# A change to a kernel

A Trainium2 kernel in Tile. Each change is traced through the code before it is run; then its result is given, and at the end why.

## The inputs

From the reference program:

~~~python
kernel_name = 'mk_gnn_resnorm_d1_gnn_r8_6c7342'
_drawn_inputs = setup_inputs
def setup_inputs(seed: int=0):
    np.random.seed(seed)
    _w = jnp.asarray
    def _rec_inputs():
        import jax
        import jax.numpy as jnp
        _gk = jax.random.key(seed)
        x = -0.0005121 + 1.001 * jax.random.normal(jax.random.fold_in(_gk, 1), (12500, 64), jnp.float32)
        _s = jax.random.randint(jax.random.fold_in(_gk, 2), (100000,), 0, 12500, jnp.int32)
        _d = jax.random.randint(jax.random.fold_in(_gk, 3), (100000,), 0, 12500, jnp.int32)
        _loop = jnp.arange(12500, dtype=jnp.int32)
        src = jnp.concatenate([_s, _d, _loop])
        dst = jnp.concatenate([_d, _s, _loop])
        _o = jnp.argsort(dst, stable=True)
        src = src[_o]
        dst = dst[_o]
        edge_attr_32 = 0.000216709 + 1.00012 * jax.random.normal(jax.random.fold_in(_gk, 12), (212500, 32), jnp.float32)
        return (x, src, dst, edge_attr_32)
    x, src, dst, edge_attr_32 = _rec_inputs()
    def _L0_gnn_setup():
        import jax, jax.numpy as jnp
        import numpy as np
        N_NODES = 6250
        N_EDGES = 100000
        D_NODE = 64
        D_EDGE = 32
        D_HID = 128
        def _mlp(x, W1, b1, W2, b2):
            return jax.nn.relu(x @ W1 + b1) @ W2 + b2
        key = jax.random.key(seed)
        ks = jax.random.split(key, 12)
        inp = {'nodes': jax.random.normal(ks[0], (N_NODES, D_NODE), dtype=jnp.float32), 'row': jax.random.randint(ks[1], (N_EDGES,), 0, N_NODES, dtype=jnp.int32), 'col': jax.random.randint(ks[2], (N_EDGES,), 0, N_NODES, dtype=jnp.int32), 'edge_features': jax.random.normal(ks[3], (N_EDGES, D_EDGE), dtype=jnp.float32)}
        d_in_msg = 2 * D_NODE + D_EDGE
        inp['mW1'] = jax.random.normal(ks[4], (d_in_msg, D_HID), dtype=jnp.float32) / np.sqrt(d_in_msg)
        inp['mb1'] = jnp.zeros((D_HID,), dtype=jnp.float32)
        inp['mW2'] = jax.random.normal(ks[5], (D_HID, D_NODE), dtype=jnp.float32) / np.sqrt(D_HID)
        inp['mb2'] = jnp.zeros((D_NODE,), dtype=jnp.float32)
        d_in_upd = 2 * D_NODE
        inp['uW1'] = jax.random.normal(ks[6], (d_in_upd, D_HID), dtype=jnp.float32) / np.sqrt(d_in_upd)
        inp['ub1'] = jnp.zeros((D_HID,), dtype=jnp.float32)
        inp['uW2'] = jax.random.normal(ks[7], (D_HID, D_NODE), dtype=jnp.float32) / np.sqrt(D_HID)
        inp['ub2'] = jnp.zeros((D_NODE,), dtype=jnp.float32)
        return inp
    _L0_gnn_all = _L0_gnn_setup()
    _L0_gnn_in = {k: v for k, v in _L0_gnn_all.items() if k in ('mW1', 'mb1', 'mW2', 'mb2', 'uW1', 'ub1', 'uW2', 'ub2')}
    del _L0_gnn_all
    return {'x': x, 'src': src, 'dst': dst, 'edge_attr_32': edge_attr_32, 'L0_gnn_mW1': _L0_gnn_in['mW1'], 'L0_gnn_mb1': _L0_gnn_in['mb1'], 'L0_gnn_mW2': _L0_gnn_in['mW2'], 'L0_gnn_mb2': _L0_gnn_in['mb2'], 'L0_gnn_uW1': _L0_gnn_in['uW1'], 'L0_gnn_ub1': _L0_gnn_in['ub1'], 'L0_gnn_uW2': _L0_gnn_in['uW2'], 'L0_gnn_ub2': _L0_gnn_in['ub2']}
def setup_inputs(seed=0):
    import zlib
    import numpy as np
    out = dict(_drawn_inputs(seed))
    spreads = {'L0_gnn_mb1': (0.0, 0.1),
     'L0_gnn_mb2': (0.0, 0.1),
     'L0_gnn_ub1': (0.0, 0.437),
     'L0_gnn_ub2': (0.0, 0.358)}
    factors = {}
    for name, (base, spread) in spreads.items():
        noise = np.random.default_rng([zlib.crc32(name.encode()), seed]).standard_normal(out[name].shape)
        drawn = base * np.exp(spread * noise) if base else spread * noise
        out[name] = jnp.asarray(drawn.astype(out[name].dtype))
    for name, factor in factors.items():
        out[name] = (out[name] * factor).astype(out[name].dtype)
    return out
~~~

## The kernel

This version passes the check below. Parts that the changes do not touch are left out, as marked.

~~~python
from contextlib import ExitStack
import numpy as np
import concourse.bass as bass
import concourse.tile as tile
from concourse import mybir
from concourse.masks import make_identity
from concourse._compat import with_exitstack
F32 = mybir.dt.float32
BF16 = mybir.dt.bfloat16
I32 = mybir.dt.int32
AF = mybir.ActivationFunctionType
ALU = mybir.AluOpType
ET = mybir.EngineType
PSUM = bass.MemoryType.PSUM
DRAM = bass.MemoryType.DRAM
P = 128
N = 12500
E = 212500
D = 64
DE = 32
H = 128
EPS = 1e-5
W = 32
# ... lines 24 to 55 stand in the diff
@with_exitstack
def ordered(ctx: ExitStack, tc: tile.TileContext, a, ok):
    nc = tc.nc
    x, out = a["x"], a["out"]
    const = ctx.enter_context(tc.tile_pool(name="const", bufs=1))
# ... lines 61 to 157 stand in the diff
    nc.scalar.dma_start(b2, a["mb2"][:, None])
    u1s = const.tile([D, H], F32, name="u1s")
    nc.scalar.dma_start(u1s, a["uW1"][D:, :])
    ux = const.tile([D + 1, H], F32, name="ux")
    nc.scalar.dma_start(ux[1 : D + 1, :], a["uW1"][:D, :])
    ub1 = const.tile([H, 1], F32, name="ub1")
# ... lines 164 to 172 stand in the diff
    wc = const.tile([H, H], F32, name="wc")
# ... lines 174 to 225 stand in the diff
        return t, c, sum(tiles_of(g))
    def window(g):
        if g >= G:
            return
        if g % SB == 0:
            n = min(SB, G - g)
            _, v = nc.values_load_multi_w_load_instructions(
                start_i[0:1, g : g + n], engines=[ET.SP, ET.DVE], min_val=0, max_val=N - 1,
                skip_runtime_bounds_check_because="they were clamped to the nodes on the chip",
# ... lines 235 to 253 stand in the diff
        pre = prp.tile([P, TG, H], F32, name="pre")
# ... lines 255 to 282 stand in the diff
        nc.vector.tensor_tensor(agg[:, at], sg[:, :W], agg[:, at], ALU.add)
        nc.vector.tensor_tensor(xc[0:1, at], sg[0:1, W:], xc[0:1, at], ALU.add)
    def update(base, p, n):
        rows, q = slice(base, base + p * n), p * n
        def load():
            xin = up.tile([P, 4, D], F32, name="xin")
            nc.sync.dma_start(xin[:p, :n], x[rows, :].rearrange("(p n) d -> p n d", p=p))
            return xin
        def first(xin):
            u_ps = ups.tile([H, CH], F32, name="u_ps")
            nc.tensor.matmul(u_ps[:, :q], wc, agg[:, rows], start=True, stop=False)
# ... lines 294 to 307 stand in the diff
            mv = up.tile([P, 4, nc.vector.BN_AGGR_DIM], F32, name="mv")
            for k in range(n):
                nc.vector.bn_stats(stats[:p, k], y[:p, k])
                nc.vector.bn_aggr(mv[:p, k], stats[:p, k])
            rstd = up.tile([P, 4], F32, name="rstd")
            nc.scalar.activation(rstd[:p, :n], mv[:p, :n, 1], AF.Sqrt, bias=eps[:p])
            return y, mv, rstd
        def third(ymr):
            y, mv, rstd = ymr
            nc.vector.reciprocal(rstd[:p, :n], rstd[:p, :n])
            o = up.tile([P, 4, D], F32, name="o")
            for k in range(n):
                nc.vector.tensor_scalar(
                    o[:p, k], y[:p, k], mv[:p, k, 0:1], rstd[:p, k : k + 1],
                    ALU.subtract, ALU.mult,
# ... lines 323 to 329 stand in the diff
        if not now and waiting and waiting[0][0] <= g:
            steps = waiting.pop(0)[1]
            now = [steps[0](), *steps[1:]]
        elif now:
            got = now[1](now[0])
# ... lines 335 to 352 stand in the diff
            step_update(g - 2)
            add(g - 2, sg)
    while now or waiting:
        step_update(G)
R = 4
FULL = E // (P * R)
TAIL = E - FULL * R * P
LOAD = 8
NEAR = 3
ROWS = (N + P + P - 1) // P * P
SUMS = H + 1
CHUNKS = [(c * P * R, P, R) for c in range(N // (P * R))]
REST = N - len(CHUNKS) * P * R
CHUNKS.append((N - REST, REST // 2, 2))
assert REST % 2 == 0 and REST // 2 <= P and 0 < TAIL < P
@with_exitstack
def unordered(ctx: ExitStack, tc: tile.TileContext, a):
    nc = tc.nc
    x, out, src, dst = a["x"], a["out"], a["src"], a["dst_cols"]
    mW1, mb1, uW1 = a["mW1"], a["mb1"], a["uW1"]
    const = ctx.enter_context(tc.tile_pool(name="zconst", bufs=1))
    dram = ctx.enter_context(tc.tile_pool(name="zdram", bufs=1, space=DRAM))
    NF = FULL * R
    src_sb = const.tile([P, NF + 1], I32, name="zsrc_sb")
    nc.sync.dma_start(src_sb, src)
    dst_sb = const.tile([P, NF + 1], I32, name="zdst_sb")
    nc.scalar.dma_start(dst_sb, dst[:, : NF + 1])
    w1ab = const.tile([D + 1, 2, H], F32, name="w1ab")
    nc.sync.dma_start(w1ab[:D], mW1[0 : 2 * D, :].rearrange("(s k) h -> k s h", s=2))
    nc.vector.memset(w1ab[D : D + 1, 0, :], 0.0)
    nc.sync.dma_start(w1ab[D : D + 1, 1, :], mb1[None, :])
    w1c = const.tile([DE, H], F32, name="w1c")
    nc.sync.dma_start(w1c, mW1[2 * D :, :])
    w2 = const.tile([H, D], F32, name="w2")
    nc.sync.dma_start(w2, a["mW2"])
    b2 = const.tile([1, D], F32, name="zb2")
    nc.sync.dma_start(b2, a["mb2"][None, :])
    u1 = const.tile([D, 2, H], F32, name="u1")
    nc.sync.dma_start(u1, uW1.rearrange("(s k) h -> k s h", s=2))
    u1b = const.tile([H, 1], F32, name="u1b")
    nc.sync.dma_start(u1b, a["ub1"][:, None])
    u2 = const.tile([H, D], F32, name="zu2")
    nc.sync.dma_start(u2, a["uW2"])
    u2b = const.tile([1, D], F32, name="zu2b")
    nc.sync.dma_start(u2b, a["ub2"][None, :])
    xT_sb = const.tile([D + 1, N], F32, name="xT_sb")
    nc.vector.memset(xT_sb[D : D + 1, :], 1.0)
    nc.scalar.dma_start(xT_sb[:D, :], a["xT"])
    ident = const.tile([P, P], F32, name="zident")
    make_identity(nc, ident)
    ones = const.tile([P, P], F32, name="zones")
    nc.vector.memset(ones, 1.0)
    eps = const.tile([P, 1], F32, name="zeps")
    nc.vector.memset(eps, EPS)
    before = const.tile([P, P], F32, name="before")
    nc.gpsimd.affine_select(
        before, ones, pattern=[[-1, P]], base=0, channel_multiplier=1,
        compare_op=ALU.is_gt, fill=0.0,
    )
    spare = const.tile([P, 1], F32, name="spare")
    nc.gpsimd.iota(spare, pattern=[[0, 1]], base=N, channel_multiplier=1,
                   allow_small_or_imprecise_dtypes=True)
    dst_f = const.tile([P, NF + 1], F32, name="zdst_f")
    away = const.tile([P, NF + 1], F32, name="away")
    nc.vector.tensor_copy(dst_f, dst_sb)
    nc.vector.tensor_scalar(away, dst_f, -1.0, spare, ALU.mult, ALU.add)
    tables = [dram.tile([ROWS, SUMS], F32, name=f"sums{r}") for r in range(R)]
    per = ROWS // P
    part = per // 3
    assert part * 3 == per
    with tc.tile_pool(name="zero", bufs=1) as zp:
        zero = zp.tile([P, part * SUMS], F32, name="zzero")
        nc.vector.memset(zero, 0.0)
        for t in tables:
            flat = t.rearrange("(p a) w -> p (a w)", p=P)
            for k in range(3):
                nc.sync.dma_start(flat[:, k * part * SUMS : (k + 1) * part * SUMS], zero)
    by_src = dram.tile([N, H], F32, name="by_src")
    by_dst = dram.tile([N, H], F32, name="zby_dst")
    with tc.tile_pool(name="nodes", bufs=3) as np_, tc.tile_pool(
        name="znodes_ps", bufs=2, space=PSUM
    ) as nps:
        for base, p, n in CHUNKS:
            s = np_.tile([P, R, H], F32, name="za")
            d = np_.tile([P, R, H], F32, name="zb")
            ps = nps.tile([P, R, 2, H], F32, name="zps")
            for k in range(n):
                nc.tensor.matmul(
                    ps[:p, k].rearrange("p s h -> p (s h)"), xT_sb[:, base + k : base + p * n : n],
                    w1ab.rearrange("k s h -> k (s h)"), start=True, stop=True,
                )
            nc.vector.tensor_copy(s[:p, :n], ps[:p, :n, 0, :])
            nc.scalar.activation(d[:p, :n], ps[:p, :n, 1, :], AF.Copy)
            rows = slice(base, base + p * n)
            nc.sync.dma_start(by_src[rows, :].rearrange("(p n) h -> p n h", p=p), s[:p, :n])
            nc.scalar.dma_start(by_dst[rows, :].rearrange("(p n) h -> p n h", p=p), d[:p, :n])
    with tc.tile_pool(name="zef", bufs=3) as efp, tc.tile_pool(
        name="zgather", bufs=NEAR + 2
    ) as gp, tc.tile_pool(name="zedge", bufs=3) as ep, tc.tile_pool(
        name="zedge_ps", bufs=2, space=PSUM
    ) as eps_:
        ef_tiles = {}
        gathered = {}
        span = LOAD * R * P
        def load(b):
            c0, c1 = b * span, min(E, (b + 1) * span)
            if c0 < c1:
                t = efp.tile([DE, span], F32, name="ef_t")
                nc.sync.dma_start(t[:, : c1 - c0], a["efT"][:, c0:c1])
# ... lines 462 to 464 left out
        def gather(g):
            m, p = tiles(g)
            s = gp.tile([P, R, H], F32, name="zs")
            d = gp.tile([P, R, H], F32, name="zd")
            for j in range(m):
                t = g * R + j
                for o, table, idx in ((s, by_src, src_sb), (d, by_dst, dst_sb)):
                    nc.gpsimd.indirect_dma_start(
                        out=o[:p, j, :], out_offset=None, in_=table[:, :],
                        in_offset=bass.IndirectOffsetOnAxis(ap=idx[:p, t : t + 1], axis=0),
                    )
            gathered[g] = s, d
        def edges(g):
            m, p = tiles(g)
            t0 = g * R
            row = eps_.tile([P, R, P], F32, name="row")
            same = ep.tile([P, R, P], F32, name="same")
            sums = ep.tile([P, R, SUMS], F32, name="sums")
            earlier = ep.tile([P, R], F32, name="earlier")
            unused = ep.tile([P, P], F32, name="unused")
            rows_to = ep.tile([P, R], I32, name="rows_to")
            go = ep.tile([P, R], F32, name="go")
            for j in range(m):
                nc.tensor.transpose(
                    row[:p, j, :p], dst_f[:p, t0 + j : t0 + j + 1].to_broadcast([p, p]),
                    ident[:p, :p],
                )
            for j in range(m):
                col = dst_f[:p, t0 + j : t0 + j + 1]
                nc.vector.scalar_tensor_tensor(
                    same[:p, j, :p], row[:p, j, :p], col, ones[:p, :p],
                    op0=ALU.is_equal, op1=ALU.mult, accum_out=sums[:p, j, H:SUMS],
                )
                nc.vector.scalar_tensor_tensor(
                    unused[:p, :p], row[:p, j, :p], col, before[:p, :p],
                    op0=ALU.is_equal, op1=ALU.mult, accum_out=earlier[:p, j : j + 1],
                )
            nc.vector.scalar_tensor_tensor(
                go[:p, :m], earlier[:p, :m], 0.0, away[:p, t0 : t0 + m],
                op0=ALU.is_gt, op1=ALU.mult,
            )
            nc.vector.tensor_tensor(rows_to[:p, :m], go[:p, :m], dst_f[:p, t0 : t0 + m], ALU.add)
# ... lines 507 to 511 left out
            s, d = gathered.pop(g)
            pre = ep.tile([P, R, H], F32, name="zpre")
            nc.vector.tensor_tensor(pre[:p, :m], hp[:p, :m], s[:p, :m], ALU.add)
            nc.vector.tensor_tensor(pre[:p, :m], pre[:p, :m], d[:p, :m], ALU.add)
            h = ep.tile([P, R, H], F32, name="zh")
            nc.scalar.activation(h[:p, :m], pre[:p, :m], AF.Relu)
# ... lines 518 to 520 left out
            nc.scalar.activation(sums[:p, :m, :H], sp[:p, :m], AF.Copy)
            for j in range(m):
                nc.gpsimd.indirect_dma_start(
                    out=tables[j][:, :],
                    out_offset=bass.IndirectOffsetOnAxis(ap=rows_to[:p, j : j + 1], axis=0),
                    in_=sums[:p, j, :], in_offset=None, compute_op=ALU.add,
# ... lines 527 to 529 left out
        for g in range(NEAR):
            gather(g)
        for g in range(FULL + 1):
            if g % LOAD == 0:
                load(g // LOAD + 2)
            if g + NEAR <= FULL:
                gather(g + NEAR)
            edges(g)
    with tc.tile_pool(name="zupd", bufs=2) as up, tc.tile_pool(
        name="zupd_in", bufs=2
    ) as ip, tc.tile_pool(name="zupd_ps", bufs=2, space=PSUM) as ups, tc.tile_pool(
        name="zupd_ps1", bufs=1, space=PSUM
    ) as ups1:
        for base, p, n in CHUNKS:
            rows = slice(base, base + p * n)
            q = p * n
            tab = ip.tile([P, R, R, SUMS], F32, name="tab")
            for r in range(R):
                eng = nc.sync if r % 2 else nc.scalar
                eng.dma_start(
                    tab[:p, r, :n], tables[r][rows, :].rearrange("(p n) w -> p n w", p=p)
                )
            xin = ip.tile([P, R, D], F32, name="zxin")
            nc.sync.dma_start(xin[:p, :n], x[rows, :].rearrange("(p n) d -> p n d", p=p))
            nc.vector.tensor_tensor(tab[:p, 0, :n], tab[:p, 0, :n], tab[:p, 1, :n], ALU.add)
            nc.vector.tensor_tensor(tab[:p, 2, :n], tab[:p, 2, :n], tab[:p, 3, :n], ALU.add)
            nc.vector.tensor_tensor(tab[:p, 0, :n], tab[:p, 0, :n], tab[:p, 2, :n], ALU.add)
            hT_ps = ups.tile([H, P * R], F32, name="hT_ps")
            cT_ps = ups1.tile([1, P * R], F32, name="cT_ps")
            for k in range(n):
                nc.tensor.transpose(hT_ps[:, k * p : (k + 1) * p], tab[:p, 0, k, :H], ident[:p, :p])
                nc.tensor.transpose(cT_ps[:, k * p : (k + 1) * p], tab[:p, 0, k, H:SUMS],
                                    ident[:p, :p])
            hT = up.tile([H, P * R], F32, name="hT")
            nc.scalar.activation(hT[:, :q], hT_ps[:, :q], AF.Copy)
            cT = up.tile([1, P * R], F32, name="cT")
            nc.vector.tensor_copy(cT[:, :q], cT_ps[:, :q])
            ag_ps = ups1.tile([D, P * R], F32, name="ag_ps")
            nc.tensor.matmul(ag_ps[:, :q], w2, hT[:, :q], start=True, stop=False)
            nc.tensor.matmul(ag_ps[:, :q], b2, cT[:, :q], start=False, stop=True)
            ag = up.tile([D, P * R], F32, name="ag")
            nc.vector.tensor_copy(ag[:, :q], ag_ps[:, :q])
            xk = up.tile([D, P * R], F32, name="xk")
            for k in range(n):
                nc.vector.tensor_copy(xk[:, k * p : (k + 1) * p],
                                      xT_sb[:D, base + k : base + q : n])
            u_ps = ups.tile([H, P * R], F32, name="zu_ps")
            nc.tensor.matmul(u_ps[:, :q], u1[:, 0, :], xk[:, :q], start=True, stop=False)
            nc.tensor.matmul(u_ps[:, :q], u1[:, 1, :], ag[:, :q], start=False, stop=True)
            u = up.tile([H, P * R], F32, name="zu")
            nc.scalar.activation(u[:, :q], u_ps[:, :q], AF.Relu, bias=u1b)
            o_ps = ups.tile([P, R, D], F32, name="o_ps")
            for k in range(n):
                nc.tensor.matmul(o_ps[:p, k], u[:, k * p : (k + 1) * p], u2,
                                 start=True, stop=False)
                nc.tensor.matmul(o_ps[:p, k], ones[:1, :p], u2b, start=False, stop=True)
            y = up.tile([P, R, D], F32, name="zy")
            nc.vector.tensor_tensor(y[:p, :n], o_ps[:p, :n], xin[:p, :n], ALU.add)
            stats = up.tile([P, R, nc.vector.BN_STATS_DIM], F32, name="zstats")
            mv = up.tile([P, R, nc.vector.BN_AGGR_DIM], F32, name="zmv")
            for k in range(n):
                nc.vector.bn_stats(stats[:p, k], y[:p, k])
                nc.vector.bn_aggr(mv[:p, k], stats[:p, k])
            rstd = up.tile([P, R], F32, name="zrstd")
            nc.scalar.activation(rstd[:p, :n], mv[:p, :n, 1], AF.Sqrt, bias=eps[:p])
            nc.vector.reciprocal(rstd[:p, :n], rstd[:p, :n])
            o = up.tile([P, R, D], F32, name="zo")
            for k in range(n):
                nc.vector.tensor_scalar(
                    o[:p, k], y[:p, k], mv[:p, k, 0:1], rstd[:p, k : k + 1],
                    ALU.subtract, ALU.mult,
                )
            nc.sync.dma_start(out[rows, :].rearrange("(p n) d -> p n d", p=p), o[:p, :n])
@with_exitstack
def gnn_layer(ctx: ExitStack, tc: tile.TileContext, a):
    nc = tc.nc
    flag = ctx.enter_context(tc.tile_pool(name="flag", bufs=1))
    ok = flag.tile([1, 1], I32, name="ok")
    with tc.manual_schedule():
        ordered(tc, a, ok)
    good = nc.values_load(ok[0:1, 0:1], min_val=0, max_val=1,
                          skip_runtime_bounds_check_because="a comparison's result")
    with tc.If(good == 0):
        with tc.manual_schedule():
            unordered(tc, a)
def kernel(**inputs):
    import concourse.bacc as bacc
    from concourse.bass_utils import run_bass_kernel_spmd
    v = {k.removeprefix("L0_gnn_"): np.asarray(a) for k, a in inputs.items()}
    x, ef = v["x"], v["edge_attr_32"]
    def padded(d, n, fill):
        return np.concatenate([d, np.full(n - len(d), fill, d.dtype)])
    arrays = {
# ... lines 623 to 629 stand in the diff
        "mW2T": v["mW2"].T,
    }
    for k in ("mW1", "mb1", "mW2", "mb2", "uW1", "ub1", "uW2", "ub2"):
        arrays[k] = v[k]
    nc = bacc.Bacc("TRN2", target_bir_lowering=False, num_devices=1)
    given, args = {}, {}
    for k, a in arrays.items():
        given[f"in_{k}"] = a = np.ascontiguousarray(a)
        args[k] = nc.dram_tensor(f"in_{k}", a.shape, mybir.dt.from_np(a.dtype),
                                 kind="ExternalInput").ap()
    args["out"] = nc.dram_tensor("out", (N, D), F32, kind="ExternalOutput").ap()
    with tile.TileContext(nc) as tc:
        gnn_layer(tc, args)
    r = run_bass_kernel_spmd(nc, [given], core_ids=[0])
    return r.results[0]["out"]
~~~

## The check

Each version is built for the chip and then run in the instruction-level simulator with its race detector on. The run must end, and the outputs must be finite and agree with the reference within bounds. A version can fail by a data race, a semaphore race, a deadlock, NaN or inf, wrong values, a read of memory that it has not written, or a refusal by the build. The simulator fills memory that was never written with NaN and refuses most reads of bytes that still belong to an earlier tile. Tile gives a tile its slot at its first write; tiles of one tag take their slots in the order in which the code first writes them, while other ready work may be reordered; a deadlock over slots is found when the kernel is built. The race detector takes semaphore waits and drains, with what follows from them, as order. Queue order serves between TensorE's matmuls and transposes, except in the row-tile case below; on another engine it does not order a compute instruction's write after an earlier compute instruction's read, whatever the distance. It also counts as data races, when nothing orders them, two engines on one PSUM bank and 32-partition quadrant, reads included; two matmuls from different row tiles of one tiling mode into one bank and quadrant; and two Pool instructions in which different Q7 cores both read or both write the same 16 partitions, the cores being counted from each operand's start partition. A wait on an engine's compute instruction covers its earlier compute instructions. Most reads of SBUF or PSUM bytes last written under another tensor's name are refused, padding included.

## Change 1, to the kernel above

~~~diff
--- before.py
+++ after.py
@@ -24,32 +24,26 @@
 TG = 3
 GE = TG * P
 G = (E + GE - 1) // GE
-GB = (G + P - 1) // P
 SB = 4
-AHEAD = 12
+AHEAD = 16
+NEXT = 4
 NT = (E + P - 1) // P
 NP = N + 44
 CH = 512
 def tiles_of(g):
     n = min(GE, E - g * GE)
     return [min(P, n - j * P) for j in range((n + P - 1) // P)]
-def runs(sizes):
-    if len(set(sizes)) == 1:
-        return [(0, len(sizes), sizes[0])]
-    return [(j, 1, p) for j, p in enumerate(sizes)]
 def plan():
     import math
-    ends = [c * CH for c in range(1, N // CH + 1)] + [N]
-    chunks, b, g = [], 0, 0
-    for e in ends:
-        while g < G:
-            q = min(1.0, g * GE / E)
-            margin = 6.0 * math.sqrt((E - N) * q * (1 - q)) * N / E + 6
-            if g * GE * N / E - margin >= e:
-                break
-            g += 1
+    def node(g, sign):
+        q = min(1.0, g * GE / E)
+        return g * GE * N / E + sign * (6.0 * math.sqrt((E - N) * q * (1 - q)) * N / E + 6)
+    chunks, b = [], 0
+    for e in [c * CH for c in range(1, N // CH + 1)] + [N]:
+        opens = next((g for g in range(G) if node(g, 1) + W >= b), G)
+        closes = next((g for g in range(G) if node(g, -1) >= e), G)
         n = e - b
-        chunks.append((b, P, n // P, g) if n % P == 0 else (b, n // 2, 2, g))
+        chunks.append((b, *((P, n // P) if n % P == 0 else (n // 2, 2)), opens, closes))
         b = e
     return chunks
 PLAN = plan()
@@ -61,97 +55,87 @@
     dram = ctx.enter_context(tc.tile_pool(name="dram", bufs=1, space=DRAM))
     gp = ctx.enter_context(tc.tile_pool(name="gather", bufs=AHEAD + 2))
     stp = ctx.enter_context(tc.tile_pool(name="st", bufs=3))
-    bp = ctx.enter_context(tc.tile_pool(name="bout", bufs=3))
+    bp = ctx.enter_context(tc.tile_pool(name="bout", bufs=2))
+    iop = ctx.enter_context(tc.tile_pool(name="iota_ps", bufs=1, space=PSUM))
+    ups = ctx.enter_context(tc.tile_pool(name="upd_ps", bufs=1, space=PSUM))
     early = ctx.enter_context(ExitStack())
     temp = early.enter_context(tc.tile_pool(name="temp", bufs=1))
-    ones = const.tile([P, P], F32, name="ones")
-    nc.vector.memset(ones, 1.0)
-    xc = const.tile([D + 1, NP], F32, name="xc")
-    nc.sync.dma_start(xc[0:1, :].rearrange("o (p n) -> o p n", p=P), ones[:, : NP // P])
-    w1 = const.tile([D + 1, 2, H], F32, name="w1")
-    nc.vector.memset(w1[0:1, 0, :], 0.0)
-    nc.scalar.dma_start(w1[1 : D + 1], a["mW1"][0 : 2 * D, :].rearrange("(s k) h -> k s h", s=2))
-    nc.scalar.dma_start(w1[0:1, 1, :], a["mb1"][None, :])
-    step = 2048
-    for i, c0 in enumerate(range(0, N, step)):
-        c1 = min(N, c0 + step)
-        (nc.scalar, nc.sync)[i % 2].dma_start(xc[1 : D + 1, c0:c1], a["xT"][:, c0:c1])
     src_sb = const.tile([P, NT], I32, name="src_sb")
-    nc.sync.dma_start(src_sb, a["src"])
-    NW = 8
-    wm = [const.tile([2 * DE, H], F32, name=f"wm{i}") for i in range(NW)]
-    for t in wm:
-        nc.scalar.dma_start(t[DE:, :], a["mW1"][2 * D :, :])
+    first = AHEAD * TG
+    nc.sync.dma_start(src_sb[:, :first], a["src"][:, :first])
+    gathered = {}
+    def gather(g):
+        s = gp.tile([P, TG, D + W], F32, name="s")
+        for j, p in enumerate(tiles_of(g)):
+            t = g * TG + j
+            nc.gpsimd.indirect_dma_start(
+                out=s[:p, j, :D], out_offset=None, in_=x[:, :],
+                in_offset=bass.IndirectOffsetOnAxis(ap=src_sb[:p, t : t + 1], axis=0),
+            )
+        gathered[g] = s
     iota_i = const.tile([P, W], F32, name="iota_i")
     nc.gpsimd.iota(iota_i, pattern=[[1, W]], base=0, channel_multiplier=0,
                    allow_small_or_imprecise_dtypes=True)
-    place = const.tile([W, 1], F32, name="place")
-    nc.gpsimd.iota(place, pattern=[[0, 1]], base=0, channel_multiplier=1,
-                   allow_small_or_imprecise_dtypes=True)
     ident = const.tile([P, P], F32, name="ident")
     make_identity(nc, ident)
-    ident_b = const.tile([P, P], BF16, name="ident_b")
-    nc.vector.tensor_copy(ident_b, ident)
+    for g in range(AHEAD):
+        gather(g)
+    ones = const.tile([P, P], F32, name="ones")
+    nc.vector.memset(ones, 1.0)
     eps = const.tile([P, 1], F32, name="eps")
     nc.vector.memset(eps, EPS)
-    by_src = dram.tile([N, H], F32, name="by_src")
-    by_dst = dram.tile([N + W, H], F32, name="by_dst")
     zero = const.tile([W, H], F32, name="zero")
     nc.vector.memset(zero, 0.0)
-    nps = early.enter_context(tc.tile_pool(name="nodes_ps", bufs=4, space=PSUM))
-    def table(s, to):
-        for i, (base, p, n, _) in enumerate(PLAN):
-            ps = nps.tile([P, 4, H], F32, name="ps")
-            for k in range(n):
-                nc.tensor.matmul(ps[:p, k], xc[:, base + k : base + p * n : n], w1[:, s, :],
-                                 start=True, stop=True)
-            t = bp.tile([P, 4, H], F32, name="t")
-            if i % 2:
-                nc.vector.tensor_copy(t[:p, :n], ps[:p, :n])
-            else:
-                nc.scalar.activation(t[:p, :n], ps[:p, :n], AF.Copy)
-            (nc.scalar, nc.sync)[i % 2].dma_start(
-                to[base : base + p * n, :].rearrange("(p n) h -> p n h", p=p), t[:p, :n])
-    table(0, by_src)
-    gathered = {}
-    def gather(g):
-        s = gp.tile([P, TG, H], F32, name="s")
-        for j, p in enumerate(tiles_of(g)):
-            t = g * TG + j
-            nc.gpsimd.indirect_dma_start(
-                out=s[:p, j, :], out_offset=None, in_=by_src[:, :],
-                in_offset=bass.IndirectOffsetOnAxis(ap=src_sb[:p, t : t + 1], axis=0),
-            )
-        gathered[g] = s
-    for g in range(AHEAD):
-        gather(g)
-    nc.sync.dma_start(by_dst[N:, :], zero)
-    table(1, by_dst)
-    dst_i = temp.tile([P, GB, GE], I32, name="dst_i")
-    nc.sync.dma_start(dst_i, a["dst_rows"].rearrange("(b p) e -> p b e", p=P))
-    dst_f = temp.tile([P, GB, GE], F32, name="dst_f")
-    nc.vector.tensor_copy(dst_f, dst_i)
-    dl = const.tile([P, GB, GE], BF16, name="dl")
-    for b in range(GB):
-        nc.vector.tensor_scalar(dl[:, b, :], dst_f[:, b, :], dst_f[:, b, 0:1], None, ALU.subtract)
-    dlc = const.tile([P, G * TG], F32, name="dlc")
+    iota = iop.tile([P, W], F32, name="iota")
+    nc.vector.tensor_copy(iota, iota_i)
+    xc = const.tile([D + 1, NP], F32, name="xc")
+    first_i = temp.tile([P, G], I32, name="first_i")
+    nc.sync.dma_start(first_i, a["firsts"].to_broadcast([P, G]))
     dlc_i = temp.tile([P, G * TG], I32, name="dlc_i")
     nc.sync.dma_start(dlc_i, a["dst_cols"])
-    first_i = temp.tile([P, G], I32, name="first_i")
-    nc.sync.dma_start(first_i, a["firsts"].to_broadcast([P, G]))
+    nc.sync.dma_start(xc[0:1, :].rearrange("o (p n) -> o p n", p=P), ones[:, : NP // P])
+    w1b = const.tile([D + 1, H], F32, name="w1b")
+    nc.scalar.dma_start(w1b[0:1, :], a["mb1"][None, :])
+    nc.scalar.dma_start(w1b[1 : D + 1, :], a["mW1"][D : 2 * D, :])
+    cuts = [0, 3 * CH, 12 * CH, N]
+    for c0, c1 in zip(cuts, cuts[1:]):
+        nc.scalar.dma_start(xc[1 : D + 1, c0:c1], a["xT"][:, c0:c1])
+    NW = 6
+    wm = [const.tile([P, H], F32, name=f"wm{i}") for i in range(NW)]
+    for t in wm:
+        nc.sync.dma_start(t[:D, :], a["mW1"][:D, :])
+        nc.sync.dma_start(t[D + W :, :], a["mW1"][2 * D :, :])
+    nc.sync.dma_start(src_sb[:, first:], a["src"][:, first:])
     first_f = temp.tile([P, G], F32, name="first_f")
     nc.vector.tensor_copy(first_f, first_i)
+    start_f = temp.tile([1, G], F32, name="start_f")
+    nc.vector.tensor_scalar(start_f, first_f[0:1, :], 0.0, float(N - 1), ALU.max, ALU.min)
+    start_i = const.tile([1, G], I32, name="start_i")
+    nc.vector.tensor_copy(start_i, start_f)
+    dlc = const.tile([P, G * TG], F32, name="dlc")
     nc.vector.tensor_copy(dlc, dlc_i)
     nc.vector.tensor_tensor(
         dlc.rearrange("p (g j) -> p g j", j=TG), dlc.rearrange("p (g j) -> p g j", j=TG),
         first_f.unsqueeze(2).to_broadcast([P, G, TG]), ALU.subtract,
     )
-    start_f = temp.tile([1, G], F32, name="start_f")
-    nc.vector.tensor_scalar(start_f, first_f[0:1, :], 0.0, float(N - 1), ALU.max, ALU.min)
-    start_i = const.tile([1, G], I32, name="start_i")
-    nc.vector.tensor_copy(start_i, start_f)
-    agg = const.tile([P, NP], F32, name="agg")
-    nc.vector.memset(agg, 0.0)
+    by_dst = dram.tile([N + W, H], F32, name="by_dst")
+    nc.sync.dma_start(by_dst[N:, :], zero)
+    tables = list(PLAN)
+    def table():
+        base, p, n, _, _ = tables.pop(0)
+        ps = ups.tile([H, CH], F32, name="u_ps").rearrange("p (n h) -> p n h", n=4)
+        for k in range(n):
+            nc.tensor.matmul(ps[:p, k], xc[:, base + k : base + p * n : n], w1b,
+                             start=True, stop=True)
+        t = bp.tile([P, 4, H], F32, name="t")
+        nc.scalar.activation(t[:p, :n], ps[:p, :n], AF.Copy)
+        nc.scalar.dma_start(
+            by_dst[base : base + p * n, :].rearrange("(p n) h -> p n h", p=p), t[:p, :n])
+    def tables_for(g):
+        while tables and tables[0][3] <= g:
+            table()
+    SOON = NEXT + 4
+    tables_for(SOON)
     w2t = const.tile([D, H], F32, name="w2t")
     nc.scalar.dma_start(w2t, a["mW2T"])
     b2 = const.tile([D, 1], F32, name="b2")
@@ -164,9 +148,9 @@
     nc.scalar.dma_start(ub1, a["ub1"][:, None])
     u2 = const.tile([H, D], F32, name="u2")
     nc.scalar.dma_start(u2, a["uW2"])
-    u2b = const.tile([1, D], F32, name="u2b")
-    nc.scalar.dma_start(u2b, a["ub2"][None, :])
-    wps = nps.tile([P, 4, H], F32, name="ps")
+    u2b = const.tile([P, D], F32, name="u2b")
+    nc.scalar.dma_start(u2b, a["ub2"][None, :].to_broadcast([P, D]))
+    wps = ups.tile([H, CH], F32, name="u_ps").rearrange("p (n h) -> p n h", n=4)
     nc.tensor.matmul(wps[:, 0], w2t, u1s, start=True, stop=True)
     nc.tensor.matmul(wps[0:1, 1], b2, u1s, start=True, stop=True)
     nc.tensor.matmul(wps[:, 2, 0:1], u1s, b2, start=True, stop=True)
@@ -174,52 +158,46 @@
     nc.vector.tensor_copy(wc, wps[:, 0])
     nc.vector.tensor_copy(ux[0:1, :], wps[0:1, 1])
     nc.vector.tensor_tensor(ub1, ub1, wps[:, 2, 0:1], ALU.subtract)
-    valid = temp.tile([P, GB], F32, name="valid")
-    nc.vector.memset(valid, 0.0)
-    off = temp.tile([P, GE], F32, name="off")
-    for b in range(GB):
-        p = min(P, G - b * P)
-        nc.vector.tensor_scalar(off[:p], dst_f[:p, b, :], dst_f[:p, b, 0:1], (1 - W) / 2,
-                                ALU.subtract, ALU.add)
-        nc.vector.tensor_tensor(off[:p], off[:p], off[:p], ALU.mult)
-        nc.vector.tensor_scalar(off[:p], off[:p], ((W - 1) / 2) ** 2, 0.0, ALU.is_le, ALU.add,
-                                accum_out=valid[:p, b : b + 1])
+    off = temp.tile([P, G * TG], F32, name="off")
+    valid = temp.tile([P, 1], F32, name="valid")
+    nc.vector.scalar_tensor_tensor(off, dlc, 1.0 - W, dlc, op0=ALU.add, op1=ALU.mult)
+    nc.vector.tensor_scalar(off, off, 0.0, 0.0, ALU.is_le, ALU.add, accum_out=valid)
     bound = temp.tile([1, G], F32, name="bound")
-    lim, g0 = 0, 0
-    for base, p, n, g in PLAN:
-        if g > g0:
-            nc.vector.memset(bound[:, g0:g], float(lim))
-        g0, lim = g, base + p * n
-    if g0 < G:
-        nc.vector.memset(bound[:, g0:], float(lim))
-    late = temp.tile([1, G], F32, name="late")
-    nlate = temp.tile([1, 1], F32, name="nlate")
-    nc.vector.tensor_tensor(late, start_f, bound, ALU.is_lt)
-    nc.vector.tensor_reduce(nlate, late, mybir.AxisListType.X, ALU.add)
-    vps = nps.tile([P, 4, H], F32, name="ps")
-    nc.tensor.matmul(vps[0:1, 0, :GB], ones[:, 0:1], valid, start=True, stop=True)
+    wrong = temp.tile([1, 2, G], F32, name="wrong")
+    lo, hi = np.zeros(G), np.full(G, float(N))
+    for base, p, n, opens, closes in PLAN:
+        lo[closes:] = base + p * n
+        hi[:opens] = np.minimum(hi[:opens], base - W)
+    def steps(v):
+        at = [0, *(np.flatnonzero(np.diff(v)) + 1).tolist(), len(v)]
+        return [(i, j, float(v[i])) for i, j in zip(at, at[1:])]
+    for k, (v, op) in enumerate(((lo, ALU.is_lt), (hi, ALU.is_gt))):
+        for i, j, value in steps(v):
+            nc.vector.memset(bound[:, i:j], value)
+        nc.vector.tensor_tensor(wrong[:, k], start_f, bound, op)
+    nwrong = temp.tile([1, 1], F32, name="nwrong")
+    nc.vector.tensor_reduce(nwrong, wrong, mybir.AxisListType.XY, ALU.add)
+    vps = ups.tile([H, CH], F32, name="u_ps")
+    nc.tensor.matmul(vps[0:1, 0:1], ones[:, 0:1], valid, start=True, stop=True)
     nv = temp.tile([1, 1], F32, name="nv")
-    nc.vector.tensor_reduce(nv, vps[0:1, 0, :GB], mybir.AxisListType.X, ALU.add)
-    nc.vector.tensor_tensor(nv, nv, nlate, ALU.subtract)
+    nc.vector.tensor_tensor(nv, vps[0:1, 0:1], nwrong, ALU.subtract)
     nc.vector.tensor_scalar(ok, nv, float(E), None, ALU.is_equal)
+    agg = const.tile([P, NP], F32, name="agg")
+    nc.vector.memset(agg, 0.0)
     early.close()
     ep = ctx.enter_context(tc.tile_pool(name="edge", bufs=3))
     up = ctx.enter_context(tc.tile_pool(name="upd", bufs=2))
-    iop = ctx.enter_context(tc.tile_pool(name="iota_ps", bufs=1, space=PSUM))
-    bcp = ctx.enter_context(tc.tile_pool(name="bc_ps", bufs=2, space=PSUM))
+    xtp = ctx.enter_context(tc.tile_pool(name="xt_ps", bufs=2, space=PSUM))
     prp = ctx.enter_context(tc.tile_pool(name="pre_ps", bufs=2, space=PSUM))
     sgp = ctx.enter_context(tc.tile_pool(name="sg_ps", bufs=2, space=PSUM))
-    ups = ctx.enter_context(tc.tile_pool(name="upd_ps", bufs=1, space=PSUM))
-    iota = iop.tile([P, W], F32, name="iota")
-    nc.vector.tensor_copy(iota, iota_i)
-    counts = const.tile([W, G], F32, name="counts")
-    st, starts, hs, ohs = {}, {}, {}, {}
+    counts = const.tile([D + W, G], F32, name="counts")
+    st, starts, hs = {}, {}, {}
     def inputs(b):
         if b * SB >= G:
             return
         c0, c1 = b * SB * GE, min(E, (b + 1) * SB * GE)
-        t = stp.tile([2 * DE, SB * GE], F32, name="st")
-        nc.sync.dma_start(t[DE:, : c1 - c0], a["efT"][:, c0:c1])
+        t = stp.tile([P, SB * GE], F32, name="st")
+        nc.sync.dma_start(t[D + W :, : c1 - c0], a["efT"][:, c0:c1])
         st[b] = t
     def columns(g):
         t, c = st[g // SB], (g % SB) * GE
@@ -235,19 +213,24 @@
             )
             for i in range(n):
                 starts[g + i] = v[i]
-        nc.sync.dma_start(wm[g % NW][:W, :], by_dst[bass.ds(starts[g], W), :])
-    def places(g):
+        nc.sync.dma_start(wm[g % NW][D : D + W, :], by_dst[bass.ds(starts[g], W), :])
+    def onehot(g):
         if g >= G:
             return
+        nc.vector.tensor_tensor(
+            gathered[g][:, :, D:], iota.unsqueeze(1).to_broadcast([P, TG, W]),
+            dlc[:, g * TG : (g + 1) * TG].unsqueeze(2).to_broadcast([P, TG, W]), ALU.is_equal,
+        )
+    def turn(g):
+        if g >= G:
+            return
+        s = gathered[g]
         t, c, n = columns(g)
-        b, k = divmod(g, P)
-        bc = bcp.tile([W, GE], F32, name="bc")
-        nc.tensor.matmul(bc[:, :n], ident_b[:, k : k + 1].to_broadcast([P, W]), dl[:, b, :n],
-                         start=True, stop=True)
-        nc.vector.tensor_scalar(
-            t[:W, c : c + n], bc[:, :n], place, 0.0, ALU.is_equal, ALU.add,
-            accum_out=counts[:, g : g + 1],
-        )
+        xt = xtp.tile([D + W, GE], F32, name="xt")
+        for j, p in enumerate(tiles_of(g)):
+            nc.tensor.transpose(xt[:, j * P : j * P + p], s[:p, j, :], ident[:p, :p])
+        nc.scalar.activation(t[: D + W, c : c + n], xt[:, :n], AF.Copy,
+                             accum_out=counts[:, g : g + 1])
     def hidden(g):
         t, c, n = columns(g)
         sizes = tiles_of(g)
@@ -255,28 +238,21 @@
         for j, p in enumerate(sizes):
             nc.tensor.matmul(pre[:p, j, :], t[:, c + j * P : c + j * P + p], wm[g % NW],
                              start=True, stop=True)
-        s = gathered.pop(g)
-        z = ep.tile([P, TG, H], F32, name="z")
         h = ep.tile([P, TG, H], F32, name="h")
-        for j, m, p in runs(sizes):
-            nc.vector.tensor_tensor(z[:p, j : j + m], pre[:p, j : j + m], s[:p, j : j + m],
-                                    ALU.add)
-            nc.scalar.activation(h[:p, j : j + m], z[:p, j : j + m], AF.Relu)
-        oh = ep.tile([P, TG, W], F32, name="oh")
-        nc.vector.tensor_tensor(
-            oh, iota.unsqueeze(1).to_broadcast([P, TG, W]),
-            dlc[:, g * TG : (g + 1) * TG].unsqueeze(2).to_broadcast([P, TG, W]), ALU.is_equal,
-        )
-        hs[g], ohs[g] = h, oh
+        if len(set(sizes)) == 1:
+            nc.scalar.activation(h, pre, AF.Relu)
+        else:
+            for j, p in enumerate(sizes):
+                nc.scalar.activation(h[:p, j, :], pre[:p, j, :], AF.Relu)
+        hs[g] = h
     def sums(g):
-        h, oh = hs.pop(g), ohs.pop(g)
+        h, s = hs.pop(g), gathered.pop(g)
         sizes = tiles_of(g)
         sg = sgp.tile([P, 2 * W], F32, name="sg")
         for j, p in enumerate(sizes):
-            nc.tensor.matmul(sg[:, :W], h[:p, j, :], oh[:p, j, :],
+            nc.tensor.matmul(sg[:, :W], h[:p, j, :], s[:p, j, D:],
                              start=j == 0, stop=j == len(sizes) - 1)
-        nc.tensor.matmul(sg[0:1, W:], counts[:, g : g + 1], ident[:W, :W],
-                         start=True, stop=True)
+        nc.tensor.transpose(sg[0:1, W:], counts[D:, g : g + 1], ident[D : D + W, D : D + W])
         return sg
     def add(g, sg):
         at = bass.ds(starts.pop(g), W)
@@ -294,14 +270,15 @@
             nc.tensor.matmul(u_ps[:, :q], ux, xc[:, rows], start=False, stop=True)
             u = up.tile([H, CH], F32, name="u")
             nc.scalar.activation(u[:, :q], u_ps[:, :q], AF.Relu, bias=ub1)
+            nc.vector.tensor_tensor(xin[:p, :n], xin[:p, :n],
+                                    u2b[:p].unsqueeze(1).to_broadcast([p, n, D]), ALU.add)
             return xin, u
         def second(xu):
             xin, u = xu
             o_ps = ups.tile([H, CH], F32, name="u_ps")[:, : 4 * D].rearrange(
                 "p (n d) -> p n d", n=4)
             for k in range(n):
-                nc.tensor.matmul(o_ps[:p, k], u[:, k:q:n], u2, start=True, stop=False)
-                nc.tensor.matmul(o_ps[:p, k], ones[:1, :p], u2b, start=False, stop=True)
+                nc.tensor.matmul(o_ps[:p, k], u[:, k:q:n], u2, start=True, stop=True)
             y = up.tile([P, 4, D], F32, name="y")
             nc.vector.tensor_tensor(y[:p, :n], o_ps[:p, :n], xin[:p, :n], ALU.add)
             stats = up.tile([P, 4, nc.vector.BN_STATS_DIM], F32, name="stats")
@@ -323,7 +300,7 @@
                 )
             nc.sync.dma_start(out[rows, :].rearrange("(p n) d -> p n d", p=p), o[:p, :n])
         return [load, first, second, third]
-    waiting = [(g, update(base, p, n)) for base, p, n, g in PLAN]
+    waiting = [(closes, update(base, p, n)) for base, p, n, _, closes in PLAN]
     now = []
     def step_update(g):
         nonlocal now
@@ -335,18 +312,21 @@
             now = [got, *now[2:]] if len(now) > 2 else []
     inputs(0)
     inputs(1)
-    for g in range(6):
+    for g in range(NEXT):
         window(g)
-    places(0)
-    places(1)
+    onehot(0)
+    onehot(1)
+    turn(0)
     for g in range(G + 2):
         if g < G:
             if g % SB == 0:
                 inputs(g // SB + 2)
             if g + AHEAD < G:
                 gather(g + AHEAD)
-            window(g + 6)
-            places(g + 2)
+            tables_for(g + SOON)
+            window(g + NEXT)
+            onehot(g + 2)
+            turn(g + 1)
             hidden(g)
         if g > 1:
             sg = sums(g - 2)
@@ -623,7 +603,6 @@
         "x": x,
         "xT": x.T,
         "src": padded(v["src"], NT * P, 0).reshape(NT, P).T,
-        "dst_rows": padded(v["dst"], GB * P * GE, -1).reshape(GB * P, GE),
         "dst_cols": padded(v["dst"], G * TG * P, -1).reshape(G * TG, P).T,
         "firsts": v["dst"][::GE].reshape(1, G),
         "efT": ef.T,
~~~

### Trace

1. Hunks in order.
- Constants: AHEAD 16, NEXT 4; `GB` and `runs` go; `plan` adds `opens`.
- Setup: PSUM pools `iota_ps` and `upd_ps` open early and `nodes_ps` goes. `by_src` goes. `gather` reads `x` into `s[:p, j, :D]`, with `s` now [128, 3, 96]. `wm` becomes six [128, 128] tiles. `by_dst` is filled chunk by chunk through tag `u_ps`.
- `u2b` is broadcast to [128, 64]; `wps` moves to tag `u_ps`.
- `ok` is built from `dlc`, `lo` and `hi`; `agg` memset moves; `xt_ps` replaces `bc_ps`; `counts` is [96, G]; `st` is [128, 1536].
- `window` writes `wm[64:96]`; `onehot` writes `s[:, :, 64:]`; `turn` transposes `s` into `xt` and copies it into `st[:96]`.
- `hidden` drops `z` and `oh`; `sums` reads `s[:p, j, D:]` and transposes `counts`.
- `u2b` is added to `xin`; the bias matmul goes.
- Loop: `tables_for(g + 8)`, `window(g + 4)`, `onehot(g + 2)`, `turn(g + 1)`.
- Host: `dst_rows` goes.

2. Numbers. GE = 384. G = 554, since 553·384 = 212352. The last group has 148 edges, sizes [128, 20]. NT = 1661. G·TG = 1662.

3. PSUM banks. `iota` 1, `u_ps` 1 (2048 B), `xt` 2 (1536 B each), `pre` 2, `sg` 2. Total 8, which fits. Users of `u_ps` (table, `wps`, `vps`, `first`, `second`) each have their reader inside the same function, so one slot cannot form a cycle. The start=True matmuls at different columns of `ps` accumulate nothing.

4. SBUF per partition. `xc` and `agg` are 50176 B each. `s`: 18·1152 = 20736 (was 14·1536 = 21504). `st`: 3·6144 = 18432. `bout`: 4096. `src_sb` 6644, `dlc` 6648, `counts` and `start_i` 2216 each, `wm` 3072. With small constants this is about 170 KB. `temp` adds 6648·2 + 2216·4 + 4432 = 26592, for about 197 KB against about 213 KB usable. Later `edge` (4608) and `upd` (about 10.5 KB) replace `temp`. It fits.

5. Gather slots. At trip g, `gather(g+16)` comes before `sums(g-2)`, the last reader of `s[g-2]`. Live tiles are g-2 to g+16, which is 19, against 18 slots. Does this deadlock? `gather(g+16)` waits on Pool for the release of `s[g-2]`, which needs `sums(g-2)` on PE. PE instructions ahead of it are `turn(g+1)` and `hidden(g)`. They need `s[g+1]` and `onehot(g+1)`, all issued earlier. `onehot(g+2)` needs only `s[g+2]`. No printed Pool instruction in the loop other than gathers sits behind the stall. The prologue takes 16 slots; trips 0 and 1 take the last two; trip 2 waits for `sums(0)`. This is a stall without a cycle on the engines. Whether the builder under `manual_schedule` accepts a slot whose release is traced later, the Trainium skill does not say; it stays a risk of D.

6. `wm` reuse with NW = 6. `window(g+4)` writes slot (g+4)%6 = (g-2)%6, last read by `hidden(g-2)`, already traced. At g = 2: slot 0 gets window 6 after `hidden(0)`, and `hidden(6)` reads it. Rows: 0-63 hold mW1[:64], 64-95 the window, 96-127 mW1[128:]. `st` rows match: x[src], one-hot, efT. Values agree with the old sum of `by_src`, window and edge term.

7. `st` writes. `turn(g+1)` uses `st[(g+1)//4]`, loaded two blocks ahead. `inputs(b+2)` at g = 4b takes the slot of block b-1, whose last reader `hidden(4b-1)` is earlier. The DMA writes partitions 96-127, ACT writes 0-95: disjoint. `hidden(g)` reads columns that `turn(g)` wrote one trip before.

8. Last group. `gather(553)` writes j = 0 fully and j = 1 on 20 partitions. `onehot(553)` writes `[:, :, 64:]` on all and reads `dlc[:, 1659:1662]`, in range; the padding -1 matches no iota value. `turn` reads `s[:20, 1, :]`, written, fills `xt` columns 0-147, and copies n = 148. `hidden` takes the per-tile branch. No unwritten byte is read.

9. Is `by_dst` written before each window read? `tables_for(g+8)` runs every table with opens ≤ g+8 before `window(g+4)`. Window g' reaches start+31. A chunk with opens > g' has node(g', +1) + 32 < base, so a start within six sigma stays below base-32. Example: base 512; node(18, 1) = 406.6 + 6·79.3·0.0588 + 6 = 440.6, plus 32 is 472.6; node(20, 1) = 451.8 + 29.5 + 6 = 487.3, plus 32 is 519.3; opens is 20 or just below. Window 19 starts near 429 and ends near 461, inside chunk 0. Rows from N are zeroed early. Each table store is traced before the window reads that need it, so Tile draws the wait.

10. `xc` row 0. Tables read it as ones for mb1, while `add` accumulates counts into it. Is a column changed before its table? `add(g-2)` touches up to start(g-2)+31; a pending table has opens > g+8, so its base lies above that. Closed by `hi`.

11. `ok`. `off` = (dlc-31)·dlc ≤ 0 holds for 0 ≤ dlc ≤ 31; padding gives a positive product. The count is E when each group spans under 32 nodes; about 23 is typical, and `unordered` covers the rest. `bound` is rewritten after a read on DVE, which Tile orders. `off` in place overlaps exactly. `hi[:0]` for chunk 0 is empty. Both SBUF inputs start at partition 0.

12. Transposes in `turn`. Input [128, 96] fp32, output `xt[:96, 128 columns]` fp32, identity `ident[:p, :p]`: legal shapes. The ACT copy waits on all three.

13. `AF.Copy` with `accum_out`. The Trainium skill, "ScalarE activation tables: per-element evaluation and per-set limits", states that the accumulator output works the same whichever table is read, and also that Copy gets its own operand handling in the compiler back end; it names no ban. Rows 64-95 of `counts` then hold the per-slot edge counts; rows 0-63 hold unread sums of x. A refusal remains possible.

14. The transpose in `sums`. `counts[D:, g:g+1]` and `ident[64:96, 64:96]` both start at partition 64, which matches row tile 64; the output `sg[0:1, W:]` starts at partition 0. Before, this matmul read `counts[:, g]` and `ident[:W, :W]` at row 0. It now writes bank `sg`, quadrant 0, from row tile 64, directly after the matmuls into `sg[:, :W]`, which run from row 0. The Trainium skill, "PSUM — Partial Sum Buffer", states that two TensorE writes from different row tiles of one tiling mode into one bank and quadrant collide. Is the mode the same? The transpose has K = 32 and one output column group. For groups 0-552 the neighbours have K = 128, M = 128, the full array: another mode. For group 553 the last matmul is `h[:20, 1, :]` with `s[:20, 1, D:]`: K = 20 fits a 32-row tile at row 0, with M = 128 columns. The transpose follows it at row 64 with M = 1 into the same bank and quadrant, with queue order only. Row size 32 is shared; column size is 128 against 32, so as row-by-column modes they differ. `sgp` has two banks, and a reuse waits for `add` on DVE, so other pairs are ordered.

15. Update. `xin += u2b` once in `first`, read in `second`; `o_ps` matmuls are each start and stop. The sum y is unchanged.

16. Weighing. No fault is certain. The riskiest new access is the row-64 transpose into `sg` after the K = 20 matmul in group 553; it closes on `sg[:, :W]` spanning 128 output partitions against one for `sg[0:1, W:]`. Behind it rank the 19-against-18 gather slots and `accum_out` on Copy. A pass is forecast, with a bank race the likeliest failure.

Verdict before the run: it passes the check (chance of passing: 57 in 100).

### Result

The version failed with a data race.

~~~text
PsumBankConflict: PSUM bank conflict (core 0): PE WRITE(sg_19536) and the earlier PE WRITE(sg_19536) both use PSUM bank 7, partitions 0-31, and nothing orders them: the earlier instruction is PE instruction #5782 and engine PE is only synchronized with PE instructions through #5776. PSUM collision: two Tensor Engine matmuls from different row tiles (stationary operands at SBUF partitions 0 and 64, tiling mode 32x128) write the same PSUM bank quadrant (partitions 0-127 and 0-0) without ordering. The PE array runs different row tiles of one tiling mode concurrently; on trn2 this is NRT error 1004 (PSUM_COLLISION) at 4 or more fp32 columns per matmul and silently wrong sums at 1-2 columns.
Prior Instruction I-19538 :  PE Matmult wait:S[Activation_49]>=1182 out=[dt.float32@sg_19536_set:[[64, 128], [1, 32]]] in=[dt.float32@s_19130_set+160:[[288, 20], [1, 32]], dt.float32@h_19519_set+128:[[384, 20], [1, 128]]] start_tensor_calc=False stop_tensor_calc=True tile_size=(32, 128) tile_position=(0, 0) 
Current Instruction I-19539 :  PE Matmult out=[dt.float32@sg_19536_set+32:[[64, 1], [1, 32]]] in=[dt.float32@ident_88_set+8256:[[128, 32], [1, 32]], dt.float32@counts_416_set+36009:[[554, 32], [1, 1]]] start_tensor_calc=True stop_tensor_calc=True is_transpose=True tile_size=(32, 32) tile_position=(64, 0)  update:S[PE_49]+=3
~~~

## Trying a fix

Step 14 names this pair in `sums(553)`: I-19538, K = 20, tile 32x128 at row 0, then I-19539 at row 64, both in `sg_19536`, bank 7. The printed tile sizes (32, 128) and (32, 32) do not separate them: the message gives the two one tiling mode, 32x128. Starting the counts operand at partition 0 removes the second row tile.

~~~diff
--- before.py
+++ after.py
@@ -253,5 +253,6 @@
             nc.tensor.matmul(sg[:, :W], h[:p, j, :], s[:p, j, D:],
                              start=j == 0, stop=j == len(sizes) - 1)
-        nc.tensor.transpose(sg[0:1, W:], counts[D:, g : g + 1], ident[D : D + W, D : D + W])
+        nc.tensor.matmul(sg[0:1, W:], counts[:, g : g + 1], ident[: D + W, D : D + W],
+                         start=True, stop=True)
         return sg
     def add(g, sg):
~~~

Both operands now start at partition 0 with K = 96, so every write into `sg` starts at row 0. `ident[: D + W, D : D + W]` picks rows 64 to 95 of `counts`; the written, finite sums in rows 0 to 63 meet zeros. Shapes, slots and PSUM banks are unchanged. The remaining risk is a fault hidden behind this late stop, chiefly wrong values from the `accum_out` counts, and it is small. Chance of passing: 87 in 100.

The patched version passed the check.

The run bears out the cause: with every write into `sg` starting at row 0, the check passes; the patched version was not run on a chip. It is a cure, and adds no wait. It gives up the transpose form of one instruction: rows 0 to 63 of `counts` now enter as products with zero, so they must stay finite. Another place for a cure is the K = 20 matmul: at K = 128 it would use another tiling mode, but rows 20 to 127 of its part of `h` would have to be written first.

## Why change 1 failed

The rule is the message's: different row tiles of one tiling mode need ordering in one bank quadrant, and queue order is not enough. Before the change this product read `counts[:, g : g + 1]` and `ident[:W, :W]` from partition 0, the row tile of its neighbours. A chip would be exposed too: the Trainium skill, "PSUM — Partial Sum Buffer", states that different row tiles cannot use one bank at once.

The trace in hindsight. Step 14 found the exact pair and then closed it wrongly: "Row size 32 is shared; column size is 128 against 32, so as row-by-column modes they differ." It assumed without support that a narrower output puts the transpose in another mode that cannot overlap. The PSUM page's rule lets column tiles share a bank on disjoint partitions and forbids it to different row tiles of one tiling mode; both outputs here cover partition 0, and the message gives one tiling mode, 32x128. Step 16 repeated the error with "128 output partitions against one", and its "No fault is certain" was false for the same reason.

Step 5's list of PE instructions ahead of `sums(g-2)` leaves out the matmuls of `tables_for`, which need no gather slot. The secondary risks, 19 live gather tiles on 18 slots and `accum_out` on Copy, stand unchanged in the patched version, which passed.

To carry over. When a change moves a small-K matmul or transpose to another start partition, compare its row-tile size and row start with those of every neighbour that writes the same PSUM bank and quadrant, the ragged last tile included, where K can shrink into the same row-tile size (here 32 rows, at row 0 against row 64). If the two are in one tiling mode, the row starts differ and only queue order stands between the two, treat it as a collision even when their output widths differ, as with this float32 transpose, whose pair the message puts in tiling mode 32x128.
